# A change to a kernel

A Trainium2 kernel in raw Bass. Each change is traced through the code before it is run; then its result is given, and at the end why.

## The inputs

The reference program's inputs, by name, type and shape:

~~~text
x: float32 [32, 128, 128]
ctx_1024: float32 [32, 77, 128]
g_xattn: float32 [1]
g_ffn: float32 [1]
L0_xattn_w_q: float32 [128, 128]
L0_xattn_w_k: float32 [128, 128]
L0_xattn_w_v: float32 [128, 128]
L0_xattn_w_o: float32 [128, 128]
L0_ffn_sW1: float32 [1, 128, 512]
L0_ffn_sb1: float32 [1, 512]
L0_ffn_sW2: float32 [1, 512, 128]
L0_ffn_sb2: float32 [1, 128]
L0_ffn_rW1: float32 [15, 128, 256]
L0_ffn_rb1: float32 [15, 256]
L0_ffn_rW2: float32 [15, 256, 128]
L0_ffn_rb2: float32 [15, 128]
L0_ffn_gW: float32 [128, 15]
L0_ffn_gb: float32 [15]
~~~

## The kernel

This version passes the check below. Parts that the changes do not touch are left out, as marked.

~~~python
from contextlib import ExitStack
import concourse.bass as bass
from concourse import mybir
P = 128
F32 = mybir.dt.float32
F32R = mybir.dt.float32r
ALU = mybir.AluOpType
ACT = mybir.ActivationFunctionType
AX = mybir.AxisListType
EPS = 1e-5
def flamingo_kernel(nc, x, ctxT, g_xattn, g_ffn, wqT, wkT, wvT, woT, w_chunks, b1_cols, b2_rows,
                    gW, gb, ident, head_of_row, gate_rows, rev_idx, out):
    B, S, D = x.shape
    KP = ctxT.shape[1] // B
    KV = KP - 1
    H, DK = 16, 8
    HQ = P // DK // 4
    GB = 4
    NG = B // GB
    GT = GB * S
    E = gW.shape[1]
    NCH = w_chunks.shape[2]
    CR, CS = 2, 4
    AHEAD = 3
    ROUTE = 25
    assert NCH == CS + E * CR
    SCALE = float(DK) ** -0.5
    BODY = 2 * GB
    LEAD = 3
    HG = H // HQ
    KS = 3 * HQ * DK
    HH = H // 2
    VB = HH * (P + DK) + P // 2
    NF = 4
    PIECES = ((0, 1, None), (None, None, 2), (None, None, None), (3, None, None))
    PARTS = (((), (), (0, 1)), ((2, 3), (), (4,)), ((5, 6), (7,), ()), ((), (), ()))
    GR = HQ * DK
    with ExitStack() as ctx:
        def sb(name, shape, dt=F32):
            return ctx.enter_context(nc.sbuf_tensor(name, shape, dt))
        def sem(name):
            return ctx.enter_context(nc.semaphore(name))
        x_all = sb("x_all", [P, B, D])
        ctx_buf = sb("ctx_buf", [P, 2, GB * KP])
        w_qT, w_kT, w_vT, w_oT = (sb(n, [P, P]) for n in ("w_qT", "w_kT", "w_vT", "w_oT"))
        w_lo = sb("w_lo", [P, 2, NCH, P], F32R)
        b1c = sb("b1c", [P, NCH])
        b2 = sb("b2_rows", [P, D])
        b2_parts = sb("b2_parts", [P, 2, D], F32R)
        gw_sb = sb("gw_sb", [P, E])
        gb_bc = sb("gb_bc", [P, E])
        ident_sb = sb("ident_sb", [P, P])
        head_mask = sb("head_mask", [P, HQ])
        gate_pick = sb("gate_pick", [P, E + 1])
        gate_pick_r = sb("gate_pick_r", [P, E + 1], F32R)
        rev_sb = sb("rev_sb", [P, E])
        half_pow = sb("half_pow", [P, B])
        gates = sb("gates", [P, 2])
        tanh_g = sb("tanh_g", [P, 2])
        stats = sb("stats", [P, GB, 6])
# ... lines 61 to 66 left out
        k_stack = sb("k_stack", [P, HG, GB * KP])
        k_heads = sb("k_heads", [P, 2, HG, HQ, GB * KP], F32R)
        max_cols = sb("max_cols", [P, 2, HG, KS + HQ], F32R)
        ident_r = sb("ident_r", [P, P], F32R)
        v_all = sb("v_all", [P, 2, GT])
        v_den = sb("v_den", [P, 2, 2, VB])
        probs = sb("probs", [P, 2, H * S])
        den = sb("den", [P, S])
        r_den = sb("r_den", [P, S])
        onT = sb("onT", [P, 2, S])
        stats2 = sb("stats2", [P, B, 6])
# ... lines 78 to 97 left out
        psum = ctx.enter_context(nc.psum_tensor("psum", [P, 8, 512], F32))
# ... lines 99 to 101 left out
        y_ps = psum[:, 4, 0:D]
        f_ps = psum[:, 5, :]
        o_ps = [[psum[:, 6 + r, p * S:(p + 1) * S] for p in range(2)] for r in range(2)]
        passed = sem("passed")
        w_in = sem("w_in")
        x_in = sem("x_in")
        moe_in = sem("moe_in")
        zeroed = sem("zeroed")
        fill_zeroed = sem("fill_zeroed")
        tanh_done = sem("tanh_done")
        ln1_var = sem("ln1_var")
        ln1_rstd = sem("ln1_rstd")
        xn_ready = sem("xn_ready")
        front_done = sem("front_done")
        front_out = sem("front_out")
# ... lines 117 to 119 left out
        id_ready = sem("id_ready")
# ... lines 121 to 127 left out
        den_out = sem("den_out")
        rden_done = sem("rden_done")
        on_ready = sem("on_ready")
        wo_done = sem("wo_done")
        x1_done = sem("x1_done")
        ln2_var = sem("ln2_var")
        ln2_rstd = sem("ln2_rstd")
# ... lines 135 to 137 left out
        lg_done = sem("lg_done")
        soft_exp = sem("soft_exp")
        route_step = sem("route_step")
        ln1_a = sem("ln1_a")
        ln1_b = sem("ln1_b")
        stats2_done = sem("stats2_done")
        mv2_done = sem("mv2_done")
        w_raw_in = [sem(f"w_raw{r}_in") for r in range(4)]
# ... lines 146 to 167 left out
        def walk(eng, slot):
            for o in range(LEAD):
                slot(0, o)
            with eng.Fori(0, NG // 2 - 1) as i:
                for o in range(LEAD, LEAD + BODY):
                    slot(i, o)
            for o in range(LEAD, LEAD + BODY):
                slot(NG // 2 - 1, o)
        def front_bank(g, j):
            return psum[:, 5 + j % 3, :] if isinstance(g, int) and g == 0 else f_ps
        def below(i, o, limit):
            return not isinstance(i, int) or i * BODY + o < limit
        def walk_groups(eng, group):
            group(0, 0)
            with eng.Fori(0, NG // 2 - 1) as i:
                for o in (1, 2):
                    group(i, o)
            group(NG // 2 - 1, 1)
        @block.sync
        def _(sp):
            for dst, src in ((w_qT, wqT), (w_kT, wkT), (w_vT, wvT), (w_oT, woT), (ident_sb, ident),
                             (head_mask, head_of_row)):
                sp.dma_start(dst[:], src).then_inc(w_in, 16)
            def load_group(i, u):
                g = i * 2 + u
                sp.wait_ge(x_in, g * 32)
                sp.sem_inc(passed, 1)
                if not isinstance(i, int) or i > 0:
                    sp.wait_ge(front_out, (i * 2 + (u - 1)) * NF)
                    sp.sem_inc(passed, 1)
                sp.dma_start(x_all[:, bass.ds(g * GB, GB), :],
                             x[bass.ds(g * GB, GB), :, :].rearrange("b t d -> t b d")).then_inc(x_in, 16)
                sp.dma_start(ctx_buf[:, u, :], ctxT[:, bass.ds(g * (GB * KP), GB * KP)]).then_inc(x_in, 16)
            for u in range(2):
                load_group(0, u)
            with sp.Fori(1, NG // 2) as i:
                for u in range(2):
                    load_group(i, u)
            sp.wait_ge(k_heads_ready, NG)
            sp.wait_ge(v_den_ready, B)
            def load_weights(i, r):
                p = i * 4 + r
                if not isinstance(i, int) or i > 0:
                    sp.wait_ge(w_split, (i * 4 + (r - 3)) * 2)
                    sp.sem_inc(passed, 1)
                sp.dma_start(w_raw[r], w_chunks[:, :, bass.ds(p * 2, 2), :]).then_inc(w_raw_in[r], 16)
            for r in range(4):
                load_weights(0, r)
            with sp.Fori(1, NCH // 8) as i:
                for r in range(4):
                    load_weights(i, r)
            load_weights(NCH // 8, 0)
            def group(i, o):
                j = i * 2 + o
                sp.wait_ge(y_ready, j + 1)
                sp.sem_inc(passed, 1)
                sp.dma_start(out[bass.ds(j * GB, GB), :, :].rearrange("b t d -> t b d"),
                             out_buf[:, o % 2, :].rearrange("p (b d) -> p b d", b=GB)).then_inc(y_out, 16)
                sp.wait_ge(y_out, (j + 1) * 16)
                sp.sem_inc(out_free, 1)
            sp.sem_inc(out_free, 2)
            walk_groups(sp, group)
        @block.gpsimd
        def _(pool):
            pool.memset(max_cols[:].bitcast(F32), 0.0)
            pool.memset(k_stack[:], -1.0)
            pool.memset(v_den[:], 0.0).then_inc(zeroed, 1)
            pool.memset(half_pow[:], -0.5)
            pool.wait_ge(zeroed, 1)
            for r in range(2):
                for p in range(2):
                    ones = v_den[:, r, p, (1 - p) * 64:(1 - p) * 64 + HH * (P + DK)].rearrange("k (h c) -> k h c", h=HH)[:, :, 0:DK]
                    ins = pool.memset(ones, 1.0)
            ins.then_inc(zeroed, 1)
            pool.dma_start(gates[:, 0:1], g_xattn.rearrange("(a b) -> a b", a=1).partition_broadcast(P)).then_inc(moe_in, 16)
            pool.dma_start(gates[:, 1:2], g_ffn.rearrange("(a b) -> a b", a=1).partition_broadcast(P)).then_inc(moe_in, 16)
            pool.dma_start(gb_bc[:], gb.rearrange("(a e) -> a e", a=1).partition_broadcast(P)).then_inc(moe_in, 16)
            pool.dma_start(rev_sb[:], rev_idx).then_inc(moe_in, 16)
            pool.dma_start(gw_sb[:], gW).then_inc(moe_in, 16)
            pool.dma_start(gate_pick[:], gate_rows).then_inc(moe_in, 16)
            pool.wait_ge(fill_zeroed, 3)
            for r in (0, 32):
                pool.dma_start(b2[r:r + E + 1, :], b2_rows).then_inc(moe_in, 16)
            pool.dma_start(b1c[:], b1_cols).then_inc(moe_in, 16)
            pool.wait_ge(zeroed, 2)
            def rstd(g):
                pool.wait_ge(ln1_var, g + 1)
                nc.gpsimd.tensor_tensor(rstd1[:], var1[:], half_pow[:, 0:GB], ALU.pow).then_inc(ln1_rstd, 1)
            def expand_k(g, u):
                pool.wait_ge(front_out, g * NF + 2)
                pool.sem_inc(passed, 1)
                for hh in range(HQ):
                    ins = nc.gpsimd.tensor_scalar(k_heads[:, u, :, hh, :], k_stack[:], head_mask[:, hh:hh + 1], 1.0, ALU.mult, ALU.mult)
                ins.then_inc(k_heads_ready, 1)
            def place_v(i, o):
                n = i * BODY + o
                u, b = o // GB % 2, o % GB
                pool.wait_ge(front_out, (i * 2 + (o // GB + 1)) * NF)
                pool.sem_inc(passed, 1)
                if o >= 2:
                    pool.wait_ge(av_done, n * 2 - 2)
                    pool.sem_inc(passed, 1)
                for p in range(2):
                    dst = v_den[0:KV, o % 2, p, p * 64:p * 64 + HH * (P + DK)].rearrange("k (h c) -> k h c", h=HH)[:, :, 0:DK]
                    src = v_all[0:KV, u, b * P + p * 64:b * P + p * 64 + 64].rearrange("k (h c) -> k h c", h=HH)
                    ins = nc.gpsimd.tensor_copy(dst, src)
                ins.then_inc(v_den_ready, 1)
            rstd(0)
            pool.wait_ge(w_in, 6 * 16)
            expand_k(0, 0)
            rstd(1)
            def slot(i, o):
                if below(i, o, B):
                    place_v(i, o)
                if o % GB == 1 and below(i, o, B - GB):
                    expand_k(i * 2 + o // GB + 1, (o // GB + 1) % 2)
                if o % GB == 3 and below(i, o, B - 2 * GB):
                    rstd(i * 2 + o // GB + 2)
            walk(pool, slot)
            for k, cols in enumerate((slice(0, GB), slice(GB, B))):
                pool.wait_ge(ln2_var, 1)
                nc.gpsimd.tensor_tensor(rstd2[:, cols], var2[:, cols], half_pow[:, cols], ALU.pow).then_inc(ln2_rstd, 1)
            pool.wait_ge(st_done, B * HG)
            for p in range(NCH // 2):
                chunks = slice(p * 2, p * 2 + 2)
                pool.wait_ge(w_raw_in[p % 4], (p // 4 + 1) * 16)
                nc.gpsimd.tensor_scalar(w_hi[:, :, chunks, :], w_raw[p % 4], 1.0, 1.0, ALU.mult, ALU.mult).then_inc(w_split, 1)
                pool.wait_ge(w_split, p * 2 + 1)
                nc.gpsimd.tensor_tensor(w_lo[:, :, chunks, :], w_raw[p % 4], w_hi[:, :, chunks, :].bitcast(F32), ALU.subtract).then_inc(w_split, 1)
        @block.scalar
        def _(act):
            act.wait_ge(moe_in, 9 * 16)
            nc.scalar.activation(tanh_g[:], gates[:], ACT.Tanh).then_inc(tanh_done, 1)
            def leading(i, gi, unit):
                g = i * 2 + gi
                u = gi % 2
                j, hg = 1 + unit // HG, unit % HG
                src = front_bank(g, j)[hg * GR:(hg + 1) * GR]
                if hg == 0:
                    act.wait_ge(front_done, g * NF + (j + 1))
                for r in (1, 0) if j == 1 else (2, 0):
                    if j == 1:
                        ins = nc.scalar.activation(k_stack[r * GR:(r + 1) * GR, hg, :].bitcast(F32R), src[:, 0:GB * KP], ACT.Copy)
                    else:
                        ins = nc.scalar.activation(q_stack[r * GR:(r + 1) * GR, u, hg, :], src, ACT.Copy)
                ins.then_inc(front_hi, 1)
            def denominators(i, o):
                n = i * BODY + o
                act.wait_ge(av_done, n * 2 + 2)
                if o >= 1:
                    act.wait_ge(rden_done, n)
                lower, upper = o_ps[o % 2]
                nc.scalar.activation(den[0:64, :], lower[64:128, :], ACT.Copy)
                nc.scalar.activation(den[64:128, :], upper[0:64, :], ACT.Copy).then_inc(den_out, 1)
            act.wait_ge(zeroed, 2)
            act.wait_ge(fill_zeroed, 2)
            for unit in range(2 * HG):
                leading(0, 0, unit)
            def max_rows(i, o):
                u, b = o // GB % 2, o % GB
                act.wait_ge(mT_done, i * BODY + (o + 1))
                nc.scalar.activation(q_stack[KS:KS + HQ, u, :, b * S:(b + 1) * S],
                                     m_ps[KS:KS + HQ, :].rearrange("r (g s) -> r g s", g=HG), ACT.Copy).then_inc(m_ready, 1)
            def exps(i, o, g):
                n = i * BODY + o
                act.wait_ge(st_done, n * 4 + (g + 1))
                if g == 0 and o >= 2:
                    act.wait_ge(av_done, n * 2 - 2)
                nc.scalar.activation(probs[0:KV, o % 2, g * 512:(g + 1) * 512], st_ps[g % 2][0:KV, :],
                                     ACT.Exp, scale=SCALE).then_inc(exp_done, 1)
            def slot(i, o):
                parts = PARTS[o % GB] if below(i, o, B - GB) else ((), (), ())
                if o >= 2 and below(i, o, B + 2):
                    denominators(i, o - 2)
                if below(i, o, B):
                    exps(i, o, 0)
                    exps(i, o, 1)
                for unit in parts[0]:
                    leading(i, o // GB + 1, unit)
                if below(i, o, B):
                    exps(i, o, 2)
                    exps(i, o, 3)
                for unit in parts[1]:
                    leading(i, o // GB + 1, unit)
                if below(i, o + 1, B):
                    max_rows(i, o + 1)
                for unit in parts[2]:
                    leading(i, o // GB + 1, unit)
            max_rows(0, 0)
            walk(act, slot)
            def x2_leading(i, o):
                act.wait_ge(x2T_done, i * 2 + (o + 1))
                nc.scalar.activation(x2_hi[:, o % 2, :], psum[:, 6, :], ACT.Copy).then_inc(x2_hi_ready, 1)
            def logits_turned_out(i, o):
                act.wait_ge(lgT_done, i * 2 + (o + 1))
                nc.scalar.activation(lgT, psum[0:E, 7, :], ACT.Copy).then_inc(lgT_out, 1)
            def exp_logits(i, o):
                act.wait_ge(route_step, (i * 2 + o) * ROUTE + 3)
                nc.scalar.activation(weights[:], logits[:], ACT.Exp).then_inc(soft_exp, 1)
            def gelu(i, o, c):
                m = (i * 2 + o) * NCH + c
                act.wait_ge(l1_done, m + 1)
                if c < CS:
                    dst = hid_gated[(2 * o + c) % 4]
                    if isinstance(m, int) and m < 4:
                        act.wait_ge(av_done, B * 2)
                    else:
                        act.wait_ge(h_lo_ready, m - 3)
                else:
                    dst = hid[:, c % 2, :]
                    before = (i * 2 + o) * (NCH - CS) + (c - CS - 1)
                    if not isinstance(before, int) or before > 0:
                        act.wait_ge(h_gated, before)
                nc.scalar.activation(dst, psum[:, c % 2, :], ACT.Gelu, bias=b1c[:, c:c + 1]).then_inc(gelu_done, 1)
            def leading_h(i, o, c):
                m = (i * 2 + o) * NCH + c
                if c < CS:
                    act.wait_ge(gelu_done, m + 1)
                else:
                    act.wait_ge(h_gated, (i * 2 + o) * (NCH - CS) + (c - CS + 1))
                if not isinstance(m, int) or m >= 4:
                    act.wait_ge(l2_done, m - 3)
                nc.scalar.activation(h_hi[:, (2 * o + c) % 4, :], hid_gated[(2 * o + c) % 4], ACT.Copy).then_inc(h_hi_ready, 1)
            def gate_leading(i, o):
                act.wait_ge(gT_done, i * 2 + (o + 1))
                nc.scalar.activation(gatesT[0:E + 1, o % 2, :], psum[0:E + 1, 7, :], ACT.Copy).then_inc(gT_hi, 1)
            def group(i, o):
                last = isinstance(i, int) and i * 2 + o == NG - 1
                for c in range(NCH):
                    if c + 1 < NCH:
                        gelu(i, o, c + 1)
                    elif not last:
                        gelu(i, o + 1, 0)
                    leading_h(i, o, c)
                    if not last:
                        if c == 4:
                            x2_leading(i, o + 1)
                        if c == 8:
                            logits_turned_out(i, o + 1)
                        if c == 15:
                            exp_logits(i, o + 1)
                        if c == 30:
                            gate_leading(i, o + 1)
# ... lines 411 to 414 left out
            gate_leading(0, 0)
            walk_groups(act, group)
        @block.vector
        def _(dve):
            def front_stats(i, gi):
                g = i * 2 + gi
                dve.wait_ge(x_in, (g + 1) * 32)
                dve.sem_inc(passed, 1)
                for b in range(GB):
                    ins = nc.vector.bn_stats(stats[:, b, :], x_all[:, bass.ds(g * GB + b, 1), :].rearrange("p a d -> p (a d)"))
                return ins
            def front_copy(i, gi, j):
                g = i * 2 + gi
                ps = front_bank(g, j)
                dve.wait_ge(front_done, g * NF + (j + 1))
                if j == 0:
                    nc.vector.tensor_copy(xnT[:], ps).then_inc(front_out, 1)
                else:
                    nc.vector.tensor_copy(v_all[0:KV, gi % 2, :], ps[0:KV, :]).then_inc(front_out, 1)
            def trailing(i, gi, unit):
                g = i * 2 + gi
                u = gi % 2
                j, hg = 1 + unit // HG, unit % HG
                src = front_bank(g, j)[hg * GR:(hg + 1) * GR]
                dve.wait_ge(front_hi, g * (2 * HG) + (unit + 1))
                if j == 1:
                    ins = nc.vector.tensor_tensor(k_stack[2 * GR:3 * GR, hg, :].bitcast(F32R), src[:, 0:GB * KP],
                                                  k_stack[0:GR, hg, :], ALU.subtract)
                else:
                    ins = nc.vector.tensor_tensor(q_stack[GR:2 * GR, u, hg, :], src,
                                                  q_stack[0:GR, u, hg, :].bitcast(F32), ALU.subtract)
                if hg == HG - 1:
                    ins.then_inc(front_out, 1)
            def ln1(i, gi):
                g = i * 2 + gi
                front_stats(i, gi).then_inc(ln1_a, 1)
                dve.wait_ge(ln1_a, g + 1)
                dve.sem_inc(passed, 1)
                for b in range(GB):
                    ins = nc.vector.bn_aggr(mv1[:, b, :], stats[:, b, :])
                ins.then_inc(ln1_b, 1)
                dve.wait_ge(ln1_b, g + 1)
                nc.vector.tensor_scalar(var1[:], mv1[:, :, 1:2].rearrange("p b a -> p (b a)"), EPS, None, ALU.add).then_inc(ln1_var, 1)
                dve.wait_ge(ln1_rstd, g + 1)
                for b in range(GB):
                    ins = nc.vector.tensor_scalar(xn[:, b, :], x_all[:, bass.ds(g * GB + b, 1), :].rearrange("p a d -> p (a d)"),
                                                  mv1[:, b, 0:1], rstd1[:, b:b + 1], ALU.subtract, ALU.mult)
                ins.then_inc(xn_ready, 1)
            nc.vector.memset(q_stack[KS:P, :, :, :].bitcast(F32), 0.0).then_inc(fill_zeroed, 1)
            nc.vector.memset(probs[64:P, :, :], 0.0).then_inc(fill_zeroed, 1)
            nc.vector.memset(b2[:], 0.0).then_inc(fill_zeroed, 1)
            nc.vector.memset(gatesT[:].bitcast(F32), 0.0).then_inc(gates_fill, 1)
            nc.vector.memset(gated_g[:], 1.0).then_inc(gates_fill, 1)
            dve.wait_ge(zeroed, 2)
            dve.wait_ge(w_in, 6 * 16)
            nc.vector.tensor_copy(ident_r[:], ident_sb[:]).then_inc(id_ready, 1)
            ln1(0, 0)
            front_copy(0, 0, 0)
            for unit in range(2 * HG):
                trailing(0, 0, unit)
            front_copy(0, 0, 3)
            ln1(0, 1)
            def maxima(i, o, g):
                n = i * BODY + o
                if o >= 2 and g == 0:
                    dve.wait_ge(mT_done, n - 1)
                dve.wait_ge(s_done, n * 4 + (g + 1))
                nc.vector.tensor_reduce(max_cols[:, o % 2, g, KS:KS + HQ],
                                        s_ps[g % 2][:, 0:HQ * KP].rearrange("q (h k) -> q h k", h=HQ), AX.X, ALU.max).then_inc(max_done, 1)
            def residual(i, o):
                n = i * BODY + o
                dve.wait_ge(wo_done, n + 1)
                tile = x_all[:, bass.ds(n, 1), :].rearrange("p a d -> p (a d)")
                nc.vector.scalar_tensor_tensor(tile, y_ps, tanh_g[:, 0:1], tile, ALU.mult, ALU.add).then_inc(x1_done, 1)
                dve.wait_ge(x1_done, n + 1)
                dve.sem_inc(passed, 1)
                nc.vector.bn_stats(stats2[:, bass.ds(n, 1), :].rearrange("p a d -> p (a d)"), tile).then_inc(stats2_done, 1)
            def normalise(i, o):
                n = i * BODY + o
                lower, upper = o_ps[o % 2]
                dve.wait_ge(den_out, n + 1)
                nc.vector.reciprocal(r_den[:], den[:]).then_inc(rden_done, 1)
                dve.wait_ge(rden_done, n + 1)
                if o >= 2:
                    dve.wait_ge(wo_done, n - 1)
                nc.vector.tensor_tensor(onT[0:64, o % 2, :], lower[0:64, :], r_den[0:64, :], ALU.mult)
                nc.vector.tensor_tensor(onT[64:128, o % 2, :], upper[64:128, :], r_den[64:128, :], ALU.mult).then_inc(on_ready, 1)
            for g in range(HG):
                maxima(0, 0, g)
            dve.wait_ge(tanh_done, 1)
            def slot(i, o):
                coming = below(i, o, B - GB)
                parts = PARTS[o % GB] if coming else ((), (), ())
                if o >= 2 and below(i, o, B + 2):
                    normalise(i, o - 2)
                if below(i, o + 1, B):
                    maxima(i, o + 1, 0)
                    maxima(i, o + 1, 1)
                if o >= 3:
                    residual(i, o - 3)
                if coming and o % GB == 0:
                    front_copy(i, o // GB + 1, 0)
                for unit in parts[0]:
                    trailing(i, o // GB + 1, unit)
                if below(i, o + 1, B):
                    maxima(i, o + 1, 2)
                    maxima(i, o + 1, 3)
                for unit in parts[1] + parts[2]:
                    trailing(i, o // GB + 1, unit)
                if coming and o % GB == 3:
                    front_copy(i, o // GB + 1, 3)
                if o % GB == 3 and below(i, o, B - 2 * GB):
                    ln1(i, o // GB + 2)
            walk(dve, slot)
            dve.wait_ge(stats2_done, B)
            for n in range(B):
                ins = nc.vector.bn_aggr(mv2[:, n, :], stats2[:, n, :])
            ins.then_inc(mv2_done, 1)
            dve.wait_ge(mv2_done, 1)
            nc.vector.tensor_scalar(var2[:], mv2[:, :, 1:2].rearrange("p b a -> p (b a)"), EPS, None, ALU.add).then_inc(ln2_var, 1)
            dve.wait_ge(moe_in, 9 * 16)
            nc.vector.tensor_copy(gate_pick_r[:], gate_pick[:])
            nc.vector.tensor_copy(gw_parts[:, 0, :], gw_sb[:]).then_inc(b2_split, 1)
            nc.vector.tensor_copy(b2_parts[:, 0, :], b2[:]).then_inc(b2_split, 1)
            dve.wait_ge(b2_split, 2)
            nc.vector.tensor_tensor(gw_parts[:, 1, :], gw_sb[:], gw_parts[:, 0, :].bitcast(F32), ALU.subtract).then_inc(b2_split, 1)
            nc.vector.tensor_tensor(b2_parts[:, 1, :], b2[:], b2_parts[:, 0, :].bitcast(F32), ALU.subtract).then_inc(b2_split, 1)
            def normalise_group(i, o):
                j = i * 2 + o
# ... lines 544 to 554 left out
            def x2_trailing(i, o):
                dve.wait_ge(x2_hi_ready, i * 2 + (o + 1))
                nc.vector.tensor_tensor(x2_lo[:, o % 2, :], psum[:, 6, :], x2_hi[:, o % 2, :].bitcast(F32), ALU.subtract).then_inc(x2_lo_ready, 1)
# ... lines 558 to 563 left out
                def over_e(t):
                    return t[:].unsqueeze(2).broadcast_to([P, GB, E])
# ... lines 566 to 600 left out
            def gate_trailing(i, o):
                dve.wait_ge(gT_hi, i * 2 + (o + 1))
                nc.vector.tensor_tensor(gatesT[32:32 + E + 1, o % 2, :], psum[0:E + 1, 7, :],
                                        gatesT[0:E + 1, o % 2, :].bitcast(F32), ALU.subtract).then_inc(gT_lo, 1)
            def gate_hidden(i, o, c):
# ... lines 606 to 610 left out
                dve.wait_ge(h_lo_ready, j * NCH + (c - 3))
                nc.vector.tensor_tensor(hid_gated[(2 * o + c) % 4], hid[:, c % 2, :], psum[:, 2 + e % 2, :], ALU.mult).then_inc(h_gated, 1)
            def trailing_h(i, o, c):
                m = (i * 2 + o) * NCH + c
# ... lines 615 to 625 left out
            def result(i, o):
# ... lines 627 to 631 left out
                nc.vector.scalar_tensor_tensor(out_buf[:, o % 2, :], psum[:, 6, :], tanh_g[:, 1:2],
                                               x_all[:, bass.ds(j * GB, GB), :].rearrange("p a d -> p (a d)"),
                                               ALU.mult, ALU.add).then_inc(y_ready, 1)
            def group(i, o):
                first = isinstance(i, int) and i * 2 + o == 0
                last = isinstance(i, int) and i * 2 + o == NG - 1
                for c in range(NCH):
                    if CS <= c + 1 < NCH:
                        gate_hidden(i, o, c + 1)
                    if not last:
                        if c == 0:
                            normalise_group(i, o + 1)
                        if c == 5:
                            x2_trailing(i, o + 1)
                        if 12 <= c <= 13:
                            route(i, o + 1, c - 12)
                        if 16 <= c < 16 + (ROUTE - 3) // 2:
                            route(i, o + 1, 3 + 2 * (c - 16))
                    trailing_h(i, o, c)
                    if c == 2 and not first:
                        yT_leaves(i, o - 1)
                    if c == 14 and not first:
                        result(i, o - 1)
                    if not last:
                        if c == 13:
                            route(i, o + 1, 2)
                        if 16 <= c < 16 + (ROUTE - 3) // 2:
                            route(i, o + 1, 4 + 2 * (c - 16))
                        if c == 31:
                            gate_trailing(i, o + 1)
                if last:
                    yT_leaves(i, o)
                    result(i, o)
# ... lines 665 to 672 left out
        def _(pe):
            def front(i, gi, j):
                g = i * 2 + gi
                u = gi % 2
                ps = front_bank(g, j)
                if not isinstance(g, int) or g > 0:
                    pe.wait_ge(front_out, g * NF + j)
                elif j >= 3:
                    pe.wait_ge(front_out, j - 2)
                if j == 0:
                    pe.wait_ge(xn_ready, g + 1)
                    for b in range(GB):
                        ins = nc.tensor.transpose(ps[:, b * S:(b + 1) * S], xn[:, b, :], ident_sb[:])
                elif j == 1:
                    pe.wait_ge(x_in, (g + 1) * 32)
                    ins = nc.tensor.matmul(ps[:, 0:GB * KP], w_kT[:], ctx_buf[:, u, :], start=True, stop=True)
                elif j == 2:
                    pe.wait_ge(front_out, g * NF + 1)
                    ins = nc.tensor.matmul(ps, w_qT[:], xnT[:], start=True, stop=True)
                else:
                    for b in range(GB):
                        ins = nc.tensor.matmul(ps[0:KV, b * P:(b + 1) * P], ctx_buf[:, u, b * KP:b * KP + KV], w_vT[:],
                                               start=True, stop=True)
                ins.then_inc(front_done, 1)
            def scores(i, o, g):
                n = i * BODY + o
                u, b = o // GB % 2, o % GB
                if b == 0 and g == 0:
                    pe.wait_ge(k_heads_ready, i * 2 + (o // GB + 1))
                    pe.wait_ge(front_out, (i * 2 + o // GB) * NF + 3)
                if o >= 1 or g >= 2:
                    pe.wait_ge(max_done, n * 4 + (g - 1))
                rhs = k_heads[0:KS, u, g, :, b * KP:(b + 1) * KP]
                nc.tensor.matmul(s_ps[g % 2][:, 0:HQ * KP].rearrange("q (h k) -> q h k", h=HQ),
                                 q_stack[0:KS, u, g, b * S:(b + 1) * S], rhs, start=True, stop=True).then_inc(s_done, 1)
            def turn_max(i, o):
                n = i * BODY + o
                pe.wait_ge(max_done, n * 4 + 4)
                if o >= 4:
                    pe.wait_ge(x1_done, n - 3)
                for g in range(HG):
                    ins = nc.tensor.matmul(m_ps[0:KS + HQ, g * S:(g + 1) * S], max_cols[:, o % 2, g, :], ident_r[:],
                                           start=True, stop=True)
                ins.then_inc(mT_done, 1)
            def scores_t(i, o, g):
                n = i * BODY + o
                u, b = o // GB % 2, o % GB
                if g == 0:
                    pe.wait_ge(m_ready, n + 1)
                if o >= 1 or g >= 2:
                    pe.wait_ge(exp_done, n * 4 + (g - 1))
                for hh in range(HQ):
                    ins = nc.tensor.matmul(st_ps[g % 2][0:KV, hh * S:(hh + 1) * S], k_heads[:, u, g, hh, b * KP:b * KP + KV],
                                           q_stack[:, u, g, b * S:(b + 1) * S], start=True, stop=True)
                ins.then_inc(st_done, 1)
            def values(i, o, p, heads):
                n = i * BODY + o
                if p == 0 and heads[0] == 0:
                    pe.wait_ge(exp_done, n * 4 + 4)
                    pe.wait_ge(v_den_ready, n + 1)
                    if o >= 2:
                        pe.wait_ge(on_ready, n - 1)
                for h in heads:
                    ins = nc.tensor.matmul(o_ps[o % 2][p], v_den[:, o % 2, p, h * P:(h + 1) * P],
                                           probs[:, o % 2, (p * HH + h) * S:(p * HH + h + 1) * S],
                                           start=(h == 0), stop=(h == HH - 1))
                if heads[-1] == HH - 1:
                    ins.then_inc(av_done, 1)
            def project(i, o):
                n = i * BODY + o
                pe.wait_ge(on_ready, n + 1)
                if below(i, o + 3, B):
                    pe.wait_ge(m_ready, n + 4)
                else:
                    pe.wait_ge(x1_done, n)
                nc.tensor.matmul(y_ps, onT[:, o % 2, :], w_oT[:], start=True, stop=True).then_inc(wo_done, 1)
            pe.wait_ge(w_in, 6 * 16)
            pe.wait_ge(zeroed, 2)
            pe.wait_ge(id_ready, 1)
            pe.wait_ge(fill_zeroed, 2)
            for j in range(NF):
                front(0, 0, j)
            for g in range(HG):
                scores(0, 0, g)
            def slot(i, o):
                pieces = PIECES[o % GB] if below(i, o, B - GB) else (None, None, None)
                now, ahead, behind = below(i, o, B), below(i, o + 1, B), o >= 1 and below(i, o, B + 1)
                early, late = range(HH // 2), range(HH // 2, HH)
                if now:
                    scores_t(i, o, 0)
                    scores_t(i, o, 1)
                if ahead:
                    scores(i, o + 1, 0)
                    scores(i, o + 1, 1)
                if behind:
                    values(i, o - 1, 0, early)
                if pieces[0] is not None:
                    front(i, o // GB + 1, pieces[0])
                if behind:
                    values(i, o - 1, 0, late)
                if now:
                    scores_t(i, o, 2)
                    scores_t(i, o, 3)
                if o >= 3:
                    project(i, o - 3)
                if ahead:
                    scores(i, o + 1, 2)
                    scores(i, o + 1, 3)
                if pieces[1] is not None:
                    front(i, o // GB + 1, pieces[1])
                if behind:
                    values(i, o - 1, 1, early)
                if ahead:
                    turn_max(i, o + 1)
                if pieces[2] is not None:
                    front(i, o // GB + 1, pieces[2])
                if behind:
                    values(i, o - 1, 1, late)
# ... lines 791 to 869 left out
            def group(i, o):
                first = isinstance(i, int) and i * 2 + o == 0
                last = isinstance(i, int) and i * 2 + o == NG - 1
                for c in range(NCH):
                    ahead = c + AHEAD
                    if ahead < NCH:
                        if ahead >= CS and (ahead - CS) % CR == 0:
                            spread_gates(i, o, (ahead - CS) // CR)
                        layer1(i, o, ahead)
                    elif not last:
                        layer1(i, o + 1, ahead - NCH)
                    if c == 0:
                        start_yT(i, o)
                    layer2(i, o, c)
                    if c == 2:
                        output_biases(i, o)
                    if c == 9 and not first:
                        turn_yT(i, o - 1)
                    if not last:
                        if c == 0:
                            turn_x2(i, o + 1)
                        if c == 5:
                            logits_turned(i, o + 1)
                        if c == 8:
                            turn_logits(i, o + 1)
                        if c == 26:
                            turn_gates(i, o + 1)
                if last:
                    turn_yT(i, o)
# ... lines 899 to 907 left out
_INS = ["x", "ctxT", "g_xattn", "g_ffn", "wqT", "wkT", "wvT", "woT", "w_chunks", "b1_cols", "b2",
        "gW", "gb", "ident", "head_of_row", "gate_rows", "rev_idx"]
def kernel(**inputs):
# ... lines 911 to 935 left out
    for name in _INS:
        a = np.ascontiguousarray(data[name])
        arrays[f"in_{name}"] = a
        args.append(nc.dram_tensor(f"in_{name}", a.shape, mybir.dt.from_np(a.dtype), kind="ExternalInput").ap())
    shape = data["x"].shape
    args.append(nc.dram_tensor("out_0", shape, F32, kind="ExternalOutput").ap())
# ... lines 942 to 945 left out
~~~

## The check

Each version is built for the chip and then run in the instruction-level simulator with its race detector on. The run must end, and the outputs must be finite and agree with the reference within bounds. A version can fail by a data race, a semaphore race, a deadlock, NaN or inf, wrong values, a read of memory that it has not written, or a refusal by the build. The simulator fills memory that was never written with NaN and refuses most reads of bytes that still belong to an earlier tile. The race detector takes semaphore waits and drains, with what follows from them, as order. Queue order serves between TensorE's matmuls and transposes, except in the row-tile case below; on another engine it does not order a compute instruction's write after an earlier compute instruction's read, whatever the distance. It also counts as data races, when nothing orders them, two engines on one PSUM bank and 32-partition quadrant, reads included; two matmuls from different row tiles of one tiling mode into one bank and quadrant; and two Pool instructions in which different Q7 cores both read or both write the same 16 partitions, the cores being counted from each operand's start partition. A wait on an engine's compute instruction covers its earlier compute instructions. Most reads of SBUF or PSUM bytes last written under another tensor's name are refused, padding included.

## Change 1, to the kernel above

~~~diff
--- before.py
+++ after.py
@@ -32,8 +32,8 @@
     HH = H // 2
     VB = HH * (P + DK) + P // 2
     NF = 4
-    PIECES = ((0, 1, None), (None, None, 2), (None, None, None), (3, None, None))
-    PARTS = (((), (), (0, 1)), ((2, 3), (), (4,)), ((5, 6), (7,), ()), ((), (), ()))
+    PIECES = ((0, None, None), (1, None, 2), (None, None, None), (3, None, None))
+    PARTS = (((0, 1), (), (2, 3)), ((), (), (4,)), ((5, 6), (7,), ()), ((), (), ()))
     GR = HQ * DK
     with ExitStack() as ctx:
         def sb(name, shape, dt=F32):
@@ -138,8 +138,8 @@
         lg_done = sem("lg_done")
         soft_exp = sem("soft_exp")
         route_step = sem("route_step")
-        ln1_a = sem("ln1_a")
-        ln1_b = sem("ln1_b")
+        stats1_done = sem("stats1_done")
+        mv1_done = sem("mv1_done")
         stats2_done = sem("stats2_done")
         mv2_done = sem("mv2_done")
         w_raw_in = [sem(f"w_raw{r}_in") for r in range(4)]
@@ -185,9 +185,6 @@
             group(NG // 2 - 1, 1)
         @block.sync
         def _(sp):
-            for dst, src in ((w_qT, wqT), (w_kT, wkT), (w_vT, wvT), (w_oT, woT), (ident_sb, ident),
-                             (head_mask, head_of_row)):
-                sp.dma_start(dst[:], src).then_inc(w_in, 16)
             def load_group(i, u):
                 g = i * 2 + u
                 sp.wait_ge(x_in, g * 32)
@@ -198,8 +195,17 @@
                 sp.dma_start(x_all[:, bass.ds(g * GB, GB), :],
                              x[bass.ds(g * GB, GB), :, :].rearrange("b t d -> t b d")).then_inc(x_in, 16)
                 sp.dma_start(ctx_buf[:, u, :], ctxT[:, bass.ds(g * (GB * KP), GB * KP)]).then_inc(x_in, 16)
-            for u in range(2):
-                load_group(0, u)
+            load_group(0, 0)
+            for dst, src in ((w_kT, wkT), (ident_sb, ident), (w_qT, wqT), (w_vT, wvT), (head_mask, head_of_row), (w_oT, woT)):
+                sp.dma_start(dst[:], src).then_inc(w_in, 16)
+            load_group(0, 1)
+            sp.wait_ge(fill_zeroed, 2)
+            for dst, src in ((gates[:, 0:1], g_xattn.rearrange("(a b) -> a b", a=1).partition_broadcast(P)),
+                             (gates[:, 1:2], g_ffn.rearrange("(a b) -> a b", a=1).partition_broadcast(P)),
+                             (gb_bc[:], gb.rearrange("(a e) -> a e", a=1).partition_broadcast(P)),
+                             (rev_sb[:], rev_idx), (gw_sb[:], gW), (gate_pick[:], gate_rows),
+                             (b2[0:E + 1, :], b2_rows), (b2[32:32 + E + 1, :], b2_rows), (b1c[:], b1_cols)):
+                sp.dma_start(dst, src).then_inc(moe_in, 16)
             with sp.Fori(1, NG // 2) as i:
                 for u in range(2):
                     load_group(i, u)
@@ -229,32 +235,14 @@
             walk_groups(sp, group)
         @block.gpsimd
         def _(pool):
+            pool.memset(half_pow[:], -0.5)
             pool.memset(max_cols[:].bitcast(F32), 0.0)
-            pool.memset(k_stack[:], -1.0)
-            pool.memset(v_den[:], 0.0).then_inc(zeroed, 1)
-            pool.memset(half_pow[:], -0.5)
-            pool.wait_ge(zeroed, 1)
-            for r in range(2):
-                for p in range(2):
-                    ones = v_den[:, r, p, (1 - p) * 64:(1 - p) * 64 + HH * (P + DK)].rearrange("k (h c) -> k h c", h=HH)[:, :, 0:DK]
-                    ins = pool.memset(ones, 1.0)
-            ins.then_inc(zeroed, 1)
-            pool.dma_start(gates[:, 0:1], g_xattn.rearrange("(a b) -> a b", a=1).partition_broadcast(P)).then_inc(moe_in, 16)
-            pool.dma_start(gates[:, 1:2], g_ffn.rearrange("(a b) -> a b", a=1).partition_broadcast(P)).then_inc(moe_in, 16)
-            pool.dma_start(gb_bc[:], gb.rearrange("(a e) -> a e", a=1).partition_broadcast(P)).then_inc(moe_in, 16)
-            pool.dma_start(rev_sb[:], rev_idx).then_inc(moe_in, 16)
-            pool.dma_start(gw_sb[:], gW).then_inc(moe_in, 16)
-            pool.dma_start(gate_pick[:], gate_rows).then_inc(moe_in, 16)
-            pool.wait_ge(fill_zeroed, 3)
-            for r in (0, 32):
-                pool.dma_start(b2[r:r + E + 1, :], b2_rows).then_inc(moe_in, 16)
-            pool.dma_start(b1c[:], b1_cols).then_inc(moe_in, 16)
-            pool.wait_ge(zeroed, 2)
+            pool.memset(k_stack[:], -1.0).then_inc(zeroed, 1)
             def rstd(g):
                 pool.wait_ge(ln1_var, g + 1)
                 nc.gpsimd.tensor_tensor(rstd1[:], var1[:], half_pow[:, 0:GB], ALU.pow).then_inc(ln1_rstd, 1)
             def expand_k(g, u):
-                pool.wait_ge(front_out, g * NF + 2)
+                pool.wait_ge(front_out, g * NF + 1)
                 pool.sem_inc(passed, 1)
                 for hh in range(HQ):
                     ins = nc.gpsimd.tensor_scalar(k_heads[:, u, :, hh, :], k_stack[:], head_mask[:, hh:hh + 1], 1.0, ALU.mult, ALU.mult)
@@ -273,6 +261,14 @@
                     ins = nc.gpsimd.tensor_copy(dst, src)
                 ins.then_inc(v_den_ready, 1)
             rstd(0)
+            pool.memset(v_den[:], 0.0).then_inc(zeroed, 1)
+            pool.wait_ge(zeroed, 2)
+            for r in range(2):
+                for p in range(2):
+                    ones = v_den[:, r, p, (1 - p) * 64:(1 - p) * 64 + HH * (P + DK)].rearrange("k (h c) -> k h c", h=HH)[:, :, 0:DK]
+                    ins = pool.memset(ones, 1.0)
+            ins.then_inc(zeroed, 1)
+            pool.wait_ge(zeroed, 3)
             pool.wait_ge(w_in, 6 * 16)
             expand_k(0, 0)
             rstd(1)
@@ -296,17 +292,15 @@
                 nc.gpsimd.tensor_tensor(w_lo[:, :, chunks, :], w_raw[p % 4], w_hi[:, :, chunks, :].bitcast(F32), ALU.subtract).then_inc(w_split, 1)
         @block.scalar
         def _(act):
-            act.wait_ge(moe_in, 9 * 16)
-            nc.scalar.activation(tanh_g[:], gates[:], ACT.Tanh).then_inc(tanh_done, 1)
             def leading(i, gi, unit):
                 g = i * 2 + gi
                 u = gi % 2
-                j, hg = 1 + unit // HG, unit % HG
+                j, hg = unit // HG * 2, unit % HG
                 src = front_bank(g, j)[hg * GR:(hg + 1) * GR]
                 if hg == 0:
                     act.wait_ge(front_done, g * NF + (j + 1))
-                for r in (1, 0) if j == 1 else (2, 0):
-                    if j == 1:
+                for r in (1, 0) if j == 0 else (2, 0):
+                    if j == 0:
                         ins = nc.scalar.activation(k_stack[r * GR:(r + 1) * GR, hg, :].bitcast(F32R), src[:, 0:GB * KP], ACT.Copy)
                     else:
                         ins = nc.scalar.activation(q_stack[r * GR:(r + 1) * GR, u, hg, :], src, ACT.Copy)
@@ -319,10 +313,12 @@
                 lower, upper = o_ps[o % 2]
                 nc.scalar.activation(den[0:64, :], lower[64:128, :], ACT.Copy)
                 nc.scalar.activation(den[64:128, :], upper[0:64, :], ACT.Copy).then_inc(den_out, 1)
-            act.wait_ge(zeroed, 2)
-            act.wait_ge(fill_zeroed, 2)
+            act.wait_ge(zeroed, 1)
             for unit in range(2 * HG):
                 leading(0, 0, unit)
+            act.wait_ge(moe_in, 9 * 16)
+            nc.scalar.activation(tanh_g[:], gates[:], ACT.Tanh).then_inc(tanh_done, 1)
+            act.wait_ge(fill_zeroed, 3)
             def max_rows(i, o):
                 u, b = o // GB % 2, o % GB
                 act.wait_ge(mT_done, i * BODY + (o + 1))
@@ -416,28 +412,21 @@
             walk_groups(act, group)
         @block.vector
         def _(dve):
-            def front_stats(i, gi):
-                g = i * 2 + gi
-                dve.wait_ge(x_in, (g + 1) * 32)
-                dve.sem_inc(passed, 1)
-                for b in range(GB):
-                    ins = nc.vector.bn_stats(stats[:, b, :], x_all[:, bass.ds(g * GB + b, 1), :].rearrange("p a d -> p (a d)"))
-                return ins
             def front_copy(i, gi, j):
                 g = i * 2 + gi
                 ps = front_bank(g, j)
                 dve.wait_ge(front_done, g * NF + (j + 1))
-                if j == 0:
+                if j == 1:
                     nc.vector.tensor_copy(xnT[:], ps).then_inc(front_out, 1)
                 else:
                     nc.vector.tensor_copy(v_all[0:KV, gi % 2, :], ps[0:KV, :]).then_inc(front_out, 1)
             def trailing(i, gi, unit):
                 g = i * 2 + gi
                 u = gi % 2
-                j, hg = 1 + unit // HG, unit % HG
+                j, hg = unit // HG * 2, unit % HG
                 src = front_bank(g, j)[hg * GR:(hg + 1) * GR]
                 dve.wait_ge(front_hi, g * (2 * HG) + (unit + 1))
-                if j == 1:
+                if j == 0:
                     ins = nc.vector.tensor_tensor(k_stack[2 * GR:3 * GR, hg, :].bitcast(F32R), src[:, 0:GB * KP],
                                                   k_stack[0:GR, hg, :], ALU.subtract)
                 else:
@@ -445,35 +434,44 @@
                                                   q_stack[0:GR, u, hg, :].bitcast(F32), ALU.subtract)
                 if hg == HG - 1:
                     ins.then_inc(front_out, 1)
-            def ln1(i, gi):
+            def ln1_stats(i, gi):
                 g = i * 2 + gi
-                front_stats(i, gi).then_inc(ln1_a, 1)
-                dve.wait_ge(ln1_a, g + 1)
+                dve.wait_ge(x_in, (g + 1) * 32)
+                dve.sem_inc(passed, 1)
+                for b in range(GB):
+                    ins = nc.vector.bn_stats(stats[:, b, :], x_all[:, bass.ds(g * GB + b, 1), :].rearrange("p a d -> p (a d)"))
+                ins.then_inc(stats1_done, 1)
+                dve.wait_ge(stats1_done, g + 1)
                 dve.sem_inc(passed, 1)
                 for b in range(GB):
                     ins = nc.vector.bn_aggr(mv1[:, b, :], stats[:, b, :])
-                ins.then_inc(ln1_b, 1)
-                dve.wait_ge(ln1_b, g + 1)
+                ins.then_inc(mv1_done, 1)
+                dve.wait_ge(mv1_done, g + 1)
                 nc.vector.tensor_scalar(var1[:], mv1[:, :, 1:2].rearrange("p b a -> p (b a)"), EPS, None, ALU.add).then_inc(ln1_var, 1)
+            def ln1_apply(i, gi):
+                g = i * 2 + gi
                 dve.wait_ge(ln1_rstd, g + 1)
                 for b in range(GB):
                     ins = nc.vector.tensor_scalar(xn[:, b, :], x_all[:, bass.ds(g * GB + b, 1), :].rearrange("p a d -> p (a d)"),
                                                   mv1[:, b, 0:1], rstd1[:, b:b + 1], ALU.subtract, ALU.mult)
                 ins.then_inc(xn_ready, 1)
+            ln1_stats(0, 0)
+            dve.wait_ge(w_in, 6 * 16)
+            nc.vector.tensor_copy(ident_r[:], ident_sb[:]).then_inc(id_ready, 1)
             nc.vector.memset(q_stack[KS:P, :, :, :].bitcast(F32), 0.0).then_inc(fill_zeroed, 1)
-            nc.vector.memset(probs[64:P, :, :], 0.0).then_inc(fill_zeroed, 1)
+            ln1_apply(0, 0)
             nc.vector.memset(b2[:], 0.0).then_inc(fill_zeroed, 1)
             nc.vector.memset(gatesT[:].bitcast(F32), 0.0).then_inc(gates_fill, 1)
             nc.vector.memset(gated_g[:], 1.0).then_inc(gates_fill, 1)
             dve.wait_ge(zeroed, 2)
-            dve.wait_ge(w_in, 6 * 16)
-            nc.vector.tensor_copy(ident_r[:], ident_sb[:]).then_inc(id_ready, 1)
-            ln1(0, 0)
-            front_copy(0, 0, 0)
-            for unit in range(2 * HG):
+            for unit in range(HG):
+                trailing(0, 0, unit)
+            front_copy(0, 0, 1)
+            for unit in range(HG, 2 * HG):
                 trailing(0, 0, unit)
             front_copy(0, 0, 3)
-            ln1(0, 1)
+            nc.vector.memset(probs[64:P, :, :], 0.0).then_inc(fill_zeroed, 1)
+            ln1_stats(0, 1)
             def maxima(i, o, g):
                 n = i * BODY + o
                 if o >= 2 and g == 0:
@@ -481,19 +479,23 @@
                 dve.wait_ge(s_done, n * 4 + (g + 1))
                 nc.vector.tensor_reduce(max_cols[:, o % 2, g, KS:KS + HQ],
                                         s_ps[g % 2][:, 0:HQ * KP].rearrange("q (h k) -> q h k", h=HQ), AX.X, ALU.max).then_inc(max_done, 1)
+            def tile(n):
+                return x_all[:, bass.ds(n, 1), :].rearrange("p a d -> p (a d)")
             def residual(i, o):
                 n = i * BODY + o
                 dve.wait_ge(wo_done, n + 1)
-                tile = x_all[:, bass.ds(n, 1), :].rearrange("p a d -> p (a d)")
-                nc.vector.scalar_tensor_tensor(tile, y_ps, tanh_g[:, 0:1], tile, ALU.mult, ALU.add).then_inc(x1_done, 1)
+                nc.vector.scalar_tensor_tensor(tile(n), y_ps, tanh_g[:, 0:1], tile(n), ALU.mult, ALU.add).then_inc(x1_done, 1)
+            def residual_stats(i, o):
+                n = i * BODY + o
                 dve.wait_ge(x1_done, n + 1)
                 dve.sem_inc(passed, 1)
-                nc.vector.bn_stats(stats2[:, bass.ds(n, 1), :].rearrange("p a d -> p (a d)"), tile).then_inc(stats2_done, 1)
+                nc.vector.bn_stats(stats2[:, bass.ds(n, 1), :].rearrange("p a d -> p (a d)"), tile(n)).then_inc(stats2_done, 1)
+            def invert(i, o):
+                dve.wait_ge(den_out, i * BODY + (o + 1))
+                nc.vector.reciprocal(r_den[:], den[:]).then_inc(rden_done, 1)
             def normalise(i, o):
                 n = i * BODY + o
                 lower, upper = o_ps[o % 2]
-                dve.wait_ge(den_out, n + 1)
-                nc.vector.reciprocal(r_den[:], den[:]).then_inc(rden_done, 1)
                 dve.wait_ge(rden_done, n + 1)
                 if o >= 2:
                     dve.wait_ge(wo_done, n - 1)
@@ -505,26 +507,33 @@
             def slot(i, o):
                 coming = below(i, o, B - GB)
                 parts = PARTS[o % GB] if coming else ((), (), ())
-                if o >= 2 and below(i, o, B + 2):
-                    normalise(i, o - 2)
+                ended = o >= 2 and below(i, o, B + 2)
                 if below(i, o + 1, B):
                     maxima(i, o + 1, 0)
                     maxima(i, o + 1, 1)
                 if o >= 3:
                     residual(i, o - 3)
-                if coming and o % GB == 0:
-                    front_copy(i, o // GB + 1, 0)
-                for unit in parts[0]:
-                    trailing(i, o // GB + 1, unit)
+                if ended:
+                    invert(i, o - 2)
+                if o >= 3:
+                    residual_stats(i, o - 3)
+                if ended:
+                    normalise(i, o - 2)
                 if below(i, o + 1, B):
                     maxima(i, o + 1, 2)
                     maxima(i, o + 1, 3)
+                for unit in parts[0]:
+                    trailing(i, o // GB + 1, unit)
+                if coming and o % GB == 0:
+                    ln1_apply(i, o // GB + 1)
+                if coming and o % GB == 1:
+                    front_copy(i, o // GB + 1, 1)
                 for unit in parts[1] + parts[2]:
                     trailing(i, o // GB + 1, unit)
                 if coming and o % GB == 3:
                     front_copy(i, o // GB + 1, 3)
                 if o % GB == 3 and below(i, o, B - 2 * GB):
-                    ln1(i, o // GB + 2)
+                    ln1_stats(i, o // GB + 2)
             walk(dve, slot)
             dve.wait_ge(stats2_done, B)
             for n in range(B):
@@ -679,15 +688,15 @@
                     pe.wait_ge(front_out, g * NF + j)
                 elif j >= 3:
                     pe.wait_ge(front_out, j - 2)
-                if j == 0:
+                if j == 1:
                     pe.wait_ge(xn_ready, g + 1)
                     for b in range(GB):
                         ins = nc.tensor.transpose(ps[:, b * S:(b + 1) * S], xn[:, b, :], ident_sb[:])
-                elif j == 1:
+                elif j == 0:
                     pe.wait_ge(x_in, (g + 1) * 32)
                     ins = nc.tensor.matmul(ps[:, 0:GB * KP], w_kT[:], ctx_buf[:, u, :], start=True, stop=True)
                 elif j == 2:
-                    pe.wait_ge(front_out, g * NF + 1)
+                    pe.wait_ge(front_out, g * NF + 2)
                     ins = nc.tensor.matmul(ps, w_qT[:], xnT[:], start=True, stop=True)
                 else:
                     for b in range(GB):
@@ -747,9 +756,7 @@
                     pe.wait_ge(x1_done, n)
                 nc.tensor.matmul(y_ps, onT[:, o % 2, :], w_oT[:], start=True, stop=True).then_inc(wo_done, 1)
             pe.wait_ge(w_in, 6 * 16)
-            pe.wait_ge(zeroed, 2)
             pe.wait_ge(id_ready, 1)
-            pe.wait_ge(fill_zeroed, 2)
             for j in range(NF):
                 front(0, 0, j)
             for g in range(HG):
@@ -764,8 +771,13 @@
                 if ahead:
                     scores(i, o + 1, 0)
                     scores(i, o + 1, 1)
+                if o >= 3:
+                    project(i, o - 3)
                 if behind:
                     values(i, o - 1, 0, early)
+                if ahead:
+                    scores(i, o + 1, 2)
+                    scores(i, o + 1, 3)
                 if pieces[0] is not None:
                     front(i, o // GB + 1, pieces[0])
                 if behind:
@@ -773,11 +785,6 @@
                 if now:
                     scores_t(i, o, 2)
                     scores_t(i, o, 3)
-                if o >= 3:
-                    project(i, o - 3)
-                if ahead:
-                    scores(i, o + 1, 2)
-                    scores(i, o + 1, 3)
                 if pieces[1] is not None:
                     front(i, o // GB + 1, pieces[1])
                 if behind:
~~~

### Trace

1. Hunks, in order.
 - PIECES/PARTS: front piece 1 moves to slot 1 and K units 0–3 move to slot 0. This touches bank 5, front_done, front_hi and front_out.
 - ln1_a/ln1_b become stats1_done/mv1_done.
 - SP: load order changes; the nine moe_in DMAs move here behind fill_zeroed >= 2.
 - Pool: half_pow memset comes first; zeroed now counts k_stack, v_den, ones; expand_k waits front_out g*NF+1; v_den fills follow rstd(0).
 - ACT: K becomes piece 0; tanh moves after the first leading units; waits are zeroed 1 and fill_zeroed 3.
 - DVE: ln1 and residual are split, invert is split from normalise, and memsets are reordered.
 - PE: pieces 0 and 1 swap; the waits on zeroed and fill_zeroed go; project and scores 2, 3 move earlier.

2. Sizes: HQ = 128/8/4 = 4, HG = 4, KS = 96, GR = 32, BODY = 8, ROUTE unchanged. No buffer grows. Each `unit` covers one 32-partition quadrant.

3. First front trip. PE writes K to bank 5, xn's transpose to bank 6, Q to bank 7, then V to bank 5. Increments of front_out are K trailing 1, `front_copy(0, 0, 1)` 2, Q trailing 3, V copy 4. Is bank 5 reused early? `elif j >= 3: pe.wait_ge(front_out, j - 2)` waits for 1, which is K's last DVE read, itself behind ACT's front_hi. Q waits front_out 2, so xnT is written. ACT and DVE reading one bank work on different quadrants, since DVE waits for front_hi of its own unit. Closed.

4. Later groups. Slot 0 of group g issues front(g+1, 0), which waits front_out (g+1)*4, the previous V copy. DVE runs trailing 0, 1, ln1_apply, trailing 2, 3, giving +1. Slot 1 runs pieces 1 and 2, slot 2 finishes Q units 5–7, slot 3 runs V. Waits g*4+1, +2, +3 match. Can expand_k(g+1) overwrite k_heads still read for g-1? Its front_out follows PE's front in slot 4g, after scores_t of tile 4g-1 in the PE queue. Can ACT overwrite k_stack before expand_k(g) read it? PE's earlier `scores` waited k_heads_ready g+1 before that front. Both close.

5. SP. w_in totals 96 and all readers wait 96. moe_in totals 144. `sp.wait_ge(fill_zeroed, 2)` now means the q_stack and b2 memsets, both on DVE and in that order, so the b2 DMAs follow the b2 memset. Group 1 waits x_in 32 before mixing counts. Group 2 waits front_out 4 before reusing ctx_buf. Closed.

6. Removed PE waits. scores_t reads all 128 rows of q_stack, but waits m_ready; ACT passes `act.wait_ge(fill_zeroed, 3)` before max_rows. probs' memset is the third increment and exp_done carries it. max_cols zeros precede zeroed 1; DVE waits zeroed 2 and max_done passes that on. v_den is passed on by v_den_ready after `pool.wait_ge(zeroed, 3)`. Closed.

7. Startup cycle? DVE's ln1_stats(0,0) waits only x_in; Pool rstd(0) waits ln1_var 1; ln1_apply waits ln1_rstd; DVE then waits zeroed 2, incremented after rstd(0). ACT's tanh waits for moe_in, which SP issues after fill_zeroed 2, before probs' memset. No cycle.

8. r_den, a write after a read on DVE. invert(o-2) writes what normalise(o-3) read. At o = 3 and above `residual(i, o - 3)` comes first and waits wo_done o-2, whose project waited on_ready o-2, the end of normalise(o-3). At slot B the same wait is wo_done B-2. Closed.

9. mv1, stats, var1 and rstd1. ln1_stats(0,1) rewrites mv1 read by ln1_apply(0,0): xn_ready, PE transpose, front_done 2, then `front_copy(0, 0, 1)` on DVE give order. stats closes by mv1_done, var1 by ln1_rstd, and rstd1 by ln1_var 2, which follows ln1_apply in DVE's order.

10. project earlier. At slot o it waits on_ready o-2 (DVE slot o-1) and m_ready o+1 (already needed by scores_t(o,0)). residual(o-3) then follows, and turn_max is partly left out, though its printed `pe.wait_ge(x1_done, n - 3)` with n = o+1 asks o-2. At the end, project(B-3) asks x1_done B-3. scores(o+1,2) needs max_done of maxima(o+1,0), which DVE issues first. No cycle.

11. half_pow. Writer: `pool.memset(half_pow[:], -0.5)`, now first, without an increment of its own. Reader: `nc.gpsimd.tensor_tensor(rstd1[:], var1[:], half_pow[:, 0:GB], ALU.pow)` in rstd(0). Previously `pool.wait_ge(zeroed, 2)` stood between them, on a later memset, covering this one. That wait is gone from that place. Now only `pool.wait_ge(ln1_var, g + 1)`, with g = 0, stands there.

12. Does ln1_var carry the order? Its chain is DVE ln1_stats(0,0), x_in, and SP's unconditioned load. DVE's first zeroed wait is later, after ln1_apply(0,0). ACT's zeroed 1 does not feed DVE before that. The k_stack memset's increment covers half_pow, but Pool first waits on zeroed at `pool.wait_ge(zeroed, 2)`, after rstd(0). So neither semaphore nor drain joins write and read.

13. Could Pool's queue serve? Both touch the same partitions, hence the same cores, and two memsets lie between. The Trainium skill's GPSIMD page says a core starts the next instruction after its share of the previous one, which makes stale data improbable in practice; it also says completion gates only what waits on the semaphore. The check counts waits and drains as order, and grants queue order to TensorE. That leaves this pair open; whether distance spares a read after a write is the one uncertainty.

14. Forecast: every other access closes. The one open place is the half_pow read in rstd(0), met in the first microseconds on every schedule. A data race there is the likeliest failure; a pass remains quite possible if the detector credits the two memsets in between.

Verdict before the run: it fails with a data race (chance of passing: 42 in 100).

### Result

The version failed with a data race.

~~~text
RaceCondition: Single-core race (core 0)
READ(half_pow) without proper synchronization with prior op WRITE(half_pow) which is Pool instruction #5, but this READ is only synchronized with Pool instructions through #4.
Prior Instruction I-265 :  PL Memset out=[dt.float32@half_pow_set:[[32, 128], [1, 32]]] mode=Const constant=3204448256 
Current Instruction I-269 :  PL TensorTensor wait:S[ln1_var]>=1 out=[dt.float32@rstd1_set:[[4, 128], [1, 4]]] in=[dt.float32@var1_set:[[4, 128], [1, 4]], dt.float32@half_pow_set:[[32, 128], [1, 4]]] op=AluOpType.pow  update:S[ln1_rstd]++1
~~~

## Trying a fix

Steps 11 and 12 found it: I-265, Pool instruction #5, is the `half_pow` memset, and I-269 is the read in `rstd(0)`, whose `ln1_var` wait synchronizes Pool only through #4. Waiting for `zeroed` 1 before `rstd(0)` covers that memset.

~~~diff
--- before.py
+++ after.py
@@ -261,4 +261,5 @@
                     ins = nc.gpsimd.tensor_copy(dst, src)
                 ins.then_inc(v_den_ready, 1)
+            pool.wait_ge(zeroed, 1)
             rstd(0)
             pool.memset(v_den[:], 0.0).then_inc(zeroed, 1)
~~~

The first `zeroed` increment belongs to the `k_stack` memset, which follows the `half_pow` memset on Pool, so the wait covers both. It depends on no other engine, so it adds no cycle; later `zeroed` increments follow it and no count moves. The printed readers of `max_cols` and `k_stack` keep their waits. What remains is a second fault hidden behind this early stop, perhaps in the reordered slots or left-out lines; a pass is likely. Chance of passing: 86 in 100.

The patched version passed the check.

The run confirms that the added wait closes the pair under the check and that no second fault hid behind it; the patched version was not run on a chip. This is a cure: completion is awaited. `rstd(0)` gives up only a possible overlap with the tail of the memsets before it. The try's "`ln1_var` wait synchronizes Pool only through #4" goes further than the message, which says that of the READ; no printed Pool instruction feeds that wait.

## Why change 1 failed

The rule is the check's: waits and drains, with what follows from them, count as order, and queue order is granted between TensorE's matmuls and transposes, except in the check's row-tile case. Before the change, `pool.wait_ge(zeroed, 2)` ahead of `rstd(0)` awaited a later memset and so protected the read.

Harm on a chip is unclear. Both operands cover 128 partitions, so each core reads what it wrote. The stale read measured on the Trainium skill's GPSIMD page concerns a different core's partitions.

The trace in hindsight. The forecast before change 1 was run named the right failure and the right place. Steps 11 and 12 decided it and hold.

Step 13 left the distance open. The message settles it for this pair: two memsets in between do not spare a read after a write.

One wording in step 1 is false: "K units 0–3 move to slot 0". Units 0 and 1 already stood in slot 0, as its third part; only 2 and 3 came from slot 1. Step 10's "turn_max is partly left out" is false too: its definition and the slot's call of it are printed in full, and the wait counted there is right.

The patched version keeps the lines that steps 3 to 10 argue over, and its pass supports their closing under the check.

To carry over. When a change moves a write on an engine other than TensorE, or removes a wait before a read of it, find the wait or drain that covers the write before its first reader, on the same engine too, and follow the remaining semaphore back to see whether the writing engine feeds it.
